# A change to a kernel

A Trainium2 kernel in Tile for eight cores. Each change is traced through the code before it is run; then its result is given, and at the end why.

## The inputs

From the reference program:

~~~python
kernel_name = 'mk_seq_preln_d1_jaxref_r8_2a67a3'
~~~

The reference program's inputs, by name, type and shape, before any split over the cores:

~~~text
L0_attn_x: bfloat16 [1, 2048, 128]
L0_attn_Wq: bfloat16 [128, 128]
L0_attn_bq: bfloat16 [128]
L0_attn_Wk: bfloat16 [128, 128]
L0_attn_bk: bfloat16 [128]
L0_attn_Wv: bfloat16 [128, 128]
L0_attn_bv: bfloat16 [128]
L0_attn_Wo: bfloat16 [128, 128]
L0_attn_bo: bfloat16 [128]
L0_attn_decay_params: bfloat16 [16, 2]
L0_attn_mix_weights: bfloat16 [16, 2]
L0_ffn_Wr: bfloat16 [128, 8]
L0_ffn_br: bfloat16 [8]
L0_ffn_W1: bfloat16 [8, 128, 512]
L0_ffn_b1: bfloat16 [8, 512]
L0_ffn_W2: bfloat16 [8, 512, 128]
L0_ffn_b2: bfloat16 [8, 128]
~~~

## The kernel

This version passes the check below.

~~~python
import numpy as np
import ml_dtypes
import concourse.bass as bass
from concourse import mybir
DT = mybir.dt
BF = DT.bfloat16
F32 = DT.float32
ALU = mybir.AluOpType
AF = mybir.ActivationFunctionType
AX = mybir.AxisListType
ET = mybir.EngineType
PSUM = bass.MemoryType.PSUM
S, E, H, D, NX, FF = 2048, 128, 16, 8, 8, 512
P = 128
RS8 = float(1.0 / np.sqrt(8.0))
def input_shard_spec():
    return {}
def _head(T, g, hh):
    return 2 * (4 * T + g) + hh
def _constants():
    perm = np.zeros((P, 2, P), np.float32)
    hs = np.zeros((32, 2, 2, P), np.float32)
    hmask = np.zeros((P, 2), np.float32)
    hd0 = np.zeros((P, 2, H), np.float32)
    for row in range(P):
        g, hh, n, d = row // 32, (row // 16) % 2, (row // 8) % 2, row % 8
        hmask[row, hh] = 1
        for T in range(2):
            h = _head(T, g, hh)
            perm[h * D + d, T, row] = 1
            hs[h * 2 + n, T, 0, row] = 1
            hs[h * 2 + 1 - n, T, 1, row] = 1
            if d == 0:
                hd0[row, T, h] = 1
    ident = np.eye(P, dtype=np.float32)
    le = np.zeros((P, NX, NX), np.float32)
    for e in range(NX):
        le[:, e, : e + 1] = 1
    c1 = np.concatenate(
        [ident, perm.reshape(P, -1), hmask, hd0.reshape(P, -1), le.reshape(P, -1)], axis=1
    )
    sel = np.zeros((P, 2, 2, P), np.float32)
    for T in range(2):
        for hh in range(2):
            for g in range(4):
                for d in range(D):
                    sel[_head(T, g, hh) * D + d, T, hh, 32 * g + 8 * hh + d] = 1
    et = np.zeros((8, 8), np.float32)
    for pid in range(8):
        for r in range(1, 8):
            et[pid, r] = 256 * (7 - r) if pid + r >= 8 else 256 * (r - 1)
    return hs.reshape(32, -1).astype(ml_dtypes.bfloat16), c1.astype(ml_dtypes.bfloat16), sel.reshape(P, -1).astype(ml_dtypes.bfloat16), et
def kernel(tc, ins, outs):
    nc = tc.nc
    x = ins["L0_attn_x"][0]
    out = outs[0][0]
    hsnp, c1np, selnp, etnp = _constants()
    hsd = nc.inline_tensor(hsnp, name="hsd")
    c1d = nc.inline_tensor(c1np, name="c1d")
    seld = nc.inline_tensor(selnp, name="seld")
    etd = nc.inline_tensor(etnp, name="etd")
    mscr = nc.dram_tensor("mscr", [H, 256], BF, kind="Internal")
    with (
        tc.sbuf_pool(name="c", bufs=1) as cp,
        tc.sbuf_pool(name="w", bufs=2) as wp,
        tc.sbuf_pool(name="pp", bufs=6) as pp,
        tc.tile_pool(name="ps_s", bufs=3, space=PSUM) as pss,
        tc.tile_pool(name="ps_a", bufs=1, space=PSUM) as psa,
        tc.tile_pool(name="ps_m", bufs=1, space=PSUM) as psm,
    ):
        _body(tc, nc, ins, x, out, hsd, c1d, seld, etd, mscr, cp, wp, pp, pss, psa, psm)
def _body(tc, nc, ins, x, out, hsd, c1d, seld, etd, mscr, cp, wp, pp, pss, psa, psm):
    nvec, nact, npe, npool, nsp = nc.vector, nc.scalar, nc.tensor, nc.gpsimd, nc.sync
    def ps_tile(shape, dt=F32, name="pm"):
        return psm.tile(shape, dt, name=name, tag="pm")
    def sp_tile(name="sp"):
        return pss.tile([P, 2, 512], F32, name=name, tag="sp")
    spid = nsp.partition_id()
    xr = [cp.tile([P, 2, E], BF, name=f"x{r}") for r in range(8)]
    def load_x(r):
        b = nsp.snap(((spid + r) & 7) * 256) if r else nsp.snap(spid * 256)
        nsp.dma_start(out=xr[r][:], in_=x[bass.ds(b, 256), :].rearrange("(t p) e -> p t e", p=P))
    NC1 = c1d.shape[1]
    c1 = cp.tile([P, NC1], BF, name="c1")
    dpm = cp.tile([32, 2], BF, name="dpm")
    hs = cp.tile([32, 4, P], BF, name="hs_sel")
    brb = cp.tile([P, 2], BF, name="brb")
    nact.preload_act_table_set("natural_log_exp_and_others")
    et = cp.tile([P, 8], F32, name="et")
    wnat = cp.tile([P, 4, E], BF, name="wnat")
    bcol = cp.tile([P, 1], BF, name="bcol")
    nact.dma_start(out=dpm[:, 0:1], in_=ins["L0_attn_decay_params"].rearrange("h n -> (h n)").unsqueeze(1))
    nact.dma_start(out=dpm[:, 1:2], in_=ins["L0_attn_mix_weights"].rearrange("h n -> (h n)").unsqueeze(1))
    nact.dma_start(out=hs[:], in_=hsd[:, :].rearrange("p (a b) -> p a b", a=4))
    nact.dma_start(out=c1[:], in_=c1d[:, :])
    nact.dma_start(out=wnat[:, 0, :], in_=ins["L0_attn_Wk"][:, :])
    load_x(0)
    npool.dma_start(out=wnat[:, 1, :], in_=ins["L0_attn_Wq"][:, :])
    load_x(1)
    npool.dma_start(out=brb[:, 1:2], in_=ins["L0_attn_bk"][:].unsqueeze(1))
    npool.dma_start(out=brb[:, 0:1], in_=ins["L0_attn_bq"][:].unsqueeze(1))
    load_x(2)
    nsp.dma_start(out=wnat[:, 2, :], in_=ins["L0_attn_Wv"][:, :])
    nsp.dma_start(out=et[:], in_=etd[bass.ds(spid, 1), :].to_broadcast([P, 8]))
    vpid = nvec.partition_id()
    for r in range(3, 8):
        load_x(r)
    nsp.dma_start(out=wnat[:, 3, :], in_=ins["L0_attn_Wo"][:, :])
    nsp.dma_start(out=bcol[:, 0:1], in_=ins["L0_attn_bv"][:].unsqueeze(1))
    sel = cp.tile([P, 2, 2, P], BF, name="sel")
    w1 = cp.tile([P, NX, FF], BF, name="w1")
    w2 = cp.tile([P, NX, 4, E], BF, name="w2")
    wr = cp.tile([P, NX], BF, name="wr")
    brow = cp.tile([1, E + NX], BF, name="brow")
    b1n = cp.tile([32, P], BF, name="b1n")
    b2n = cp.tile([NX, E], BF, name="b2n")
    nsp.dma_start(out=sel[:], in_=seld[:, :].rearrange("p (a b c) -> p a b c", a=2, b=2))
    nsp.dma_start(out=brow[:, 0:E], in_=ins["L0_attn_bo"][:].unsqueeze(0))
    nsp.dma_start(out=brow[:, E : E + NX], in_=ins["L0_ffn_br"][:].unsqueeze(0))
    nsp.dma_start(out=b1n[:], in_=ins["L0_ffn_b1"].rearrange("e (c p) -> (e c) p", p=P))
    nsp.dma_start(out=b2n[:], in_=ins["L0_ffn_b2"][:, :])
    nsp.dma_start(out=wr[:], in_=ins["L0_ffn_Wr"][:, :])
    nsp.dma_start(out=w1[:], in_=ins["L0_ffn_W1"].rearrange("e h f -> h e f"))
    nsp.dma_start(out=w2[:], in_=ins["L0_ffn_W2"].rearrange("e (c p) h -> p e c h", p=P))
    o = 0
    def cslice(n):
        nonlocal o
        r = c1[:, o : o + n]
        o += n
        return r
    ident = cslice(P)
    c_perm = cslice(2 * P)
    c_hmask = cslice(2)
    c_hd0, c_le = cslice(2 * H), cslice(64)
    eps = cp.tile([P, 1], F32, name="eps")
    nvec.memset(eps[:], 1e-5)
    mhalf = cp.tile([P, 2], F32, name="mhalf")
    nvec.memset(mhalf[:], -0.5)
    ones1 = cp.tile([1, P], BF, name="ones1")
    nvec.memset(ones1[:], 1.0)
    it = cp.tile([P, 2, 258], F32, name="it")
    npool.iota(it[:, 0, :], pattern=[[1, 258]], base=0, channel_multiplier=0, allow_small_or_imprecise_dtypes=True)
    npool.iota(it[:, 1, :], pattern=[[-1, 258]], base=257, channel_multiplier=0, allow_small_or_imprecise_dtypes=True)
    def ln_stats(nt, tiles, tag, act=False):
        st = wp.tile([P, nt, 6], F32, name="bst", tag="bst" + tag, bufs=4)
        mv = wp.tile([P, nt, 2], F32, name="bmv", tag="bmv" + tag, bufs=4)
        rs = wp.tile([P, nt], F32, name="rs", tag="rs" + tag, bufs=4)
        for i, t in enumerate(tiles):
            nvec.bn_stats(out=st[:, i, :], in_=t)
            nvec.bn_aggr(out=mv[:, i, :], in_=st[:, i, :])
        if act:
            nact.activation(rs[:], mv[:, :, 1], AF.Ln, bias=eps[:])
            nact.activation(rs[:], rs[:], AF.Exp, scale=-0.5)
        else:
            npool.tensor_scalar(out=rs[:], in0=mv[:, :, 1], scalar1=1e-5, scalar2=None, op0=ALU.add)
            npool.tensor_tensor(out=rs[:], in0=rs[:], in1=mhalf[:, 0:nt], op=ALU.pow)
        return mv, rs
    XN, XT, KT, VT = {}, {}, {}, {}
    def prep_ln(r, fast):
        MV[r] = ln_stats(2, [xr[r][:, i, :] for i in range(2)], "1", act=fast)
        prep_norm(r, nvec if fast else npool)
    MV = {}
    def prep_norm(r, eng):
        mv, rs = MV[r]
        xn = wp.tile([P, 2, E], BF, name="xn", bufs=3)
        for i in range(2):
            eng.tensor_scalar(
                out=xn[:, i, :], in0=xr[r][:, i, :], scalar1=mv[:, i, 0:1], scalar2=rs[:, i : i + 1],
                op0=ALU.subtract, op1=ALU.mult,
            )
        XN[r] = xn
    def prep_xt(r, act=False):
        xT = cp.tile([P, 256], BF, name=f"xT{r}")
        pt = ps_tile([P, 2, P], BF)
        for i in range(2):
            npe.transpose(pt[:, i, :], XN[r][:, i, :], ident)
        if act:
            nact.activation(xT[:], pt[:], AF.Copy)
        else:
            nvec.tensor_copy(xT[:], pt[:])
        XT[r] = xT
    def prep_k(r):
        kt = cp.tile([P, 2, 256], BF, name=f"kt{r}")
        ps = ps_tile([P, 2, 256])
        side = nvec.snap(((vpid + r) & 8) >> 3)
        for T in range(2):
            npe.matmul(ps[:, T, :], wkT[:, T, :], XT[r][:], start=True, stop=True)
        for T in range(2):
            nvec.scalar_tensor_tensor(
                out=kt[:, T, :], in0=ps[:, T, :], scalar=brw[:, 1, T : T + 1],
                in1=tab[:, T, bass.ds(side, 1), 1:257].rearrange("p o f -> p (o f)"), op0=ALU.add, op1=ALU.mult,
            )
        KT[r] = kt
    def prep_v(r):
        vt = cp.tile([P, 2, NX, 32], BF, name=f"vt{r}")
        npool.memset(vt[:, :, :, 16:32], 1.0)
        ps = ps_tile([P, 2, P])
        for i in range(2):
            npe.matmul(ps[:, i, :], XT[r][:, i * P : i * P + P], wvT[:], start=True, stop=True)
        nvec.tensor_copy(vt[:, :, :, 0:16], ps[:].rearrange("p t (a b) -> p t a b", a=8))
        VT[r] = vt
    wkT = cp.tile([P, 2, P], BF, name="wkT")
    wqT = cp.tile([P, 2, P], BF, name="wqT")
    wvT = cp.tile([P, P], BF, name="wvT")
    dpc = cp.tile([P, 2], F32, name="dpc")
    lnp = cp.tile([P, 2], F32, name="lnp")
    tab = cp.tile([P, 2, 2, 258], BF, name="tab")
    mx = cp.tile([P, 2], F32, name="mx")
    md = cp.tile([P, 2, 2], F32, name="md")
    me = cp.tile([P, 2, 2], F32, name="me")
    msum = cp.tile([P, 2], F32, name="msum")
    mix = cp.tile([P, 2], F32, name="mix")
    mixs = cp.tile([P, 2], F32, name="mixs")
    brw = cp.tile([P, 2, 2], F32, name="brw")
    bqm = cp.tile([P, 2], F32, name="bqm")
    hm = cp.tile([P, 2], F32, name="hm")
    sc = cp.tile([P, 2, 8], F32, name="sc")
    ksp = cp.tile([P, 2, 2, P], BF, name="ksp")
    q0m = cp.tile([P, 2, 256], BF, name="q0m")
    qsp = cp.tile([P, 2, 2, 2, P], BF, name="qsp")
    def special_k(ch, T):
        ko = P if ch == 0 else 0
        tb = tab[:, T, 0, 1:129] if ch == 0 else tab[:, T, 1, 129:257]
        nvec.scalar_tensor_tensor(
            out=ksp[:, ch, T, :], in0=kb_[:, T, ko : ko + P], scalar=brw[:, 1, T : T + 1], in1=tb,
            op0=ALU.add, op1=ALU.mult,
        )
    def special_q(ch):
        t = wp.tile([P, 2, P], BF, name="qst")
        tb = tab[:, :, 1, 130:258] if ch == 0 else tab[:, :, 0, 0:128]
        nvec.tensor_tensor(out=t[:], in0=q0m[:, :, ch * P : ch * P + P], in1=tb, op=ALU.mult)
        for hh in range(2):
            nvec.tensor_scalar(
                out=qsp[:, ch, :, hh, :], in0=t[:], scalar1=hm[:, hh : hh + 1], scalar2=None, op0=ALU.mult
            )
    pro = tc.manual_schedule(engines={ET.PE, ET.Activation, ET.DVE})
    pro.__enter__()
    dvp = ps_tile([P, 2, 2, 2])
    for T in range(2):
        for w in range(2):
            npe.matmul(dvp[:, T, w, :], hs[:, 2 * T + w, :], dpm[:], start=True, stop=True)
    dv = cp.tile([P, 2, 2, 2], F32, name="dv")
    nvec.tensor_copy(dv[:], dvp[:])
    nvec.tensor_scalar(out=dpc[:], in0=dv[:, :, 0, 0], scalar1=0.01, scalar2=0.9999, op0=ALU.max, op1=ALU.min)
    nact.activation(lnp[:], dpc[:], AF.Ln)
    nact.activation(tab[:, 0, :, :], it[:], AF.Exp, scale=lnp[:, 0:1])
    MV[0] = ln_stats(2, [xr[0][:, i, :] for i in range(2)], "1", act=True)
    wps = sp_tile("wps")
    npe.matmul(wps[:, 0, 0:256], wnat[:, 0, :], c_perm[:], start=True, stop=True)
    npe.matmul(wps[:, 1, 0:256], wnat[:, 1, :], c_perm[:], start=True, stop=True)
    nvec.tensor_copy(wkT[:], wps[:, 0, 0:256].rearrange("p (a b) -> p a b", a=2))
    nact.activation(wqT[:], wps[:, 1, 0:256].rearrange("p (a b) -> p a b", a=2), AF.Copy)
    bps = ps_tile([P, 2, 2])
    for T in range(2):
        npe.matmul(bps[:, T, :], c_perm[:, T * P : T * P + P], brb[:], start=True, stop=True)
    prep_norm(0, nvec)
    nvec.tensor_copy(brw[:].rearrange("p a t -> p t a"), bps[:])
    nvec.tensor_tensor(out=mx[:], in0=dv[:, :, 0, 1], in1=dv[:, :, 1, 1], op=ALU.max)
    nvec.tensor_tensor(out=md[:], in0=dv[:, :, :, 1], in1=mx[:].unsqueeze(2).to_broadcast([P, 2, 2]), op=ALU.subtract)
    nact.activation(me[:], md[:], AF.Exp)
    prep_xt(0, act=True)
    nact.activation(tab[:, 1, :, :], it[:], AF.Exp, scale=lnp[:, 1:2])
    nvec.tensor_tensor(out=msum[:], in0=me[:, :, 0], in1=me[:, :, 1], op=ALU.add)
    nvec.reciprocal(msum[:], msum[:])
    nvec.tensor_tensor(out=mix[:], in0=me[:, :, 0], in1=msum[:], op=ALU.mult)
    nvec.tensor_scalar(out=mixs[:], in0=mix[:], scalar1=RS8, scalar2=None, op0=ALU.mult)
    nvec.tensor_tensor(out=bqm[:], in0=brw[:, 0, :], in1=mixs[:], op=ALU.mult)
    nvec.tensor_copy(hm[:], c_hmask)
    MV[1] = ln_stats(2, [xr[1][:, i, :] for i in range(2)], "1", act=True)
    qb_, kb_ = sp_tile("qb"), sp_tile("kb")
    for T in range(2):
        npe.matmul(qb_[:, T, 0:256], wqT[:, T, :], XT[0][:], start=True, stop=True)
    for T in range(2):
        npe.matmul(kb_[:, T, 0:256], wkT[:, T, :], XT[0][:], start=True, stop=True)
    nact.activation(q0m[:, 1, :], qb_[:, 1, 0:256], AF.Identity, scale=mixs[:, 1:2], bias=bqm[:, 1:2])
    nvec.tensor_scalar(
        out=q0m[:, 0, :], in0=qb_[:, 0, 0:256], scalar1=brw[:, 0, 0:1], scalar2=mixs[:, 0:1], op0=ALU.add, op1=ALU.mult
    )
    special_k(0, 0)
    special_q(0)
    special_k(0, 1)
    npe.matmul(wps[:, 0, 256:384], wnat[:, 2, :], ident[:], start=True, stop=True)
    nact.activation(wvT[:], wps[:, 0, 256:384], AF.Copy)
    for T in range(2):
        nact.activation(sc[:, T, :], et[:], AF.Exp, scale=lnp[:, T : T + 1])
    prep_norm(1, nvec)
    kown = cp.tile([P, 2, 256], BF, name="kown")
    def own_k():
        nvec.tensor_scalar(
            out=kown[:, 0, :], in0=kb_[:, 0, 0:256], scalar1=brw[:, 1, 0:1], scalar2=None, op0=ALU.add
        )
        nvec.tensor_scalar(
            out=kown[:, 1, :], in0=kb_[:, 1, 0:256], scalar1=brw[:, 1, 1:2], scalar2=None, op0=ALU.add
        )
    def special_k1():
        nvec.tensor_tensor(out=ksp[:, 1, :, :], in0=kown[:, :, 0:P], in1=tab[:, :, 1, 129:257], op=ALU.mult)
    qT = cp.tile([P, 2, 2, 2, 2, P], BF, name="qT")
    qd = cp.tile([P, 2, 2, 2, P], BF, name="qd")
    def q_sides(ch):
        qs = wp.tile([P, 2, 2, P], BF, name="qs")
        for side in range(2):
            o2 = ch * P + (2 if side == 0 else 0)
            nvec.tensor_tensor(
                out=qs[:, side, :, :], in0=q0m[:, :, ch * P : ch * P + P], in1=tab[:, :, 1 - side, o2 : o2 + P], op=ALU.mult
            )
        for hh in range(2):
            nvec.tensor_scalar(
                out=qT[:, ch, :, :, hh, :], in0=qs[:], scalar1=hm[:, hh : hh + 1], scalar2=None, op0=ALU.mult
            )
    def q_diag(ch):
        for hh in range(2):
            nvec.tensor_scalar(
                out=qd[:, ch, :, hh, :], in0=q0m[:, :, ch * P : ch * P + P], scalar1=hm[:, hh : hh + 1],
                scalar2=None, op0=ALU.mult,
            )
    QS = {}
    def make_q(ch, r):
        side = nvec.snap(((vpid + r) & 8) >> 3)
        t = wp.tile([P, 2, 2, P], BF, name="qsel", tag="qsel", bufs=3)
        for T in range(2):
            nvec.tensor_scalar(
                out=t[:, T, :, :], in0=qT[:, ch, bass.ds(side, 1), T, :, :].rearrange("p o b c -> p (o b) c"),
                scalar1=sc[:, T, r : r + 1], scalar2=None, op0=ALU.mult,
            )
        QS[ch, r] = t
    dmsk = cp.tile([P, H, P], BF, name="dmsk")
    def diag_mask():
        hd = cp.tile([P, 2, H], BF, name="hd")
        for T in range(2):
            nvec.tensor_scalar(
                out=hd[:, T, :], in0=c_hd0[:, T * H : T * H + H], scalar1=mix[:, T : T + 1], scalar2=None, op0=ALU.mult
            )
        ps = ps_tile([H, P])
        for T in range(2):
            npe.matmul(ps[:], hd[:, T, :], tab[:, T, 0, 0:P], start=(T == 0), stop=(T == 1))
        mext = cp.tile([H, 256], BF, name="mext")
        nvec.tensor_copy(mext[:, 127:255], ps[:])
        nvec.tensor_copy(mext[:, 0:127], ps[:, 127:0:-1])
        nvec.memset(mext[:, 255:256], 0.0)
        nsp.dma_start(out=mscr[:, :], in_=mext[:])
        nsp.dma_start(out=dmsk[:], in_=bass.AP(mscr, 0, [[1, P], [256, H], [1, P]]))
    woT = cp.tile([P, P], BF, name="woT")
    woP = cp.tile([P, 2, 2, E], BF, name="woP")
    bvb = cp.tile([P, P], BF, name="bvb")
    b1T = cp.tile([P, 32], F32, name="b1T")
    def wo_a():
        ps = ps_tile([P, P])
        npe.matmul(ps[:], wnat[:, 3, :], ident[:], start=True, stop=True)
        nvec.tensor_copy(woT[:], ps[:])
        npool.tensor_copy(bvb[:], bcol[:, 0:1].to_broadcast([P, P]))
    def wo_b():
        ps = ps_tile([P, 2, 2, E])
        for T in range(2):
            for hh in range(2):
                npe.matmul(ps[:, T, hh, :], sel[:, T, hh, :], woT[:], start=True, stop=True)
        nvec.tensor_copy(woP[:], ps[:])
    def b1_t():
        ps = ps_tile([P, 32], BF)
        npe.transpose(ps[:], b1n[:], ident[0:32, 0:32])
        nvec.tensor_copy(b1T[:], ps[:])
    SP, PT = {}, {}
    accs = {}
    def operands(ch, kb):
        r, kk = kb // 2, kb % 2
        if r:
            return KT[r][:, :, kk * P : kk * P + P], QS[ch, r]
        if kb == ch:
            return kown[:, :, kk * P : kk * P + P], qd[:, ch, :, :, :]
        return ksp[:, ch, :, :], qsp[:, ch, :, :, :]
    def emit_s(ch, kb):
        kt, qv = operands(ch, kb)
        a, b = sp_tile(), sp_tile()
        for T in range(2):
            for g in range(4):
                sl = slice(32 * g, 32 * g + 32)
                npe.matmul(
                    (a, b)[g // 2][:, g % 2, T * 256 : T * 256 + 256], kt[sl, T, :], qv[sl, T, :, :], start=True, stop=True
                )
        SP[ch, kb] = (a, b)
    def emit_e(ch, kb):
        res = []
        for half in range(2):
            sp = SP[ch, kb][half]
            pt = pp.tile([P, 2, 2, 2, P], BF, name="pt")
            if kb == ch:
                sm = wp.tile([P, 2, 2, 2, P], F32, name="sm")
                for gg in range(2):
                    g = 2 * half + gg
                    mk = dmsk[:].rearrange("p (t g h) i -> p t g h i", t=2, g=4)[:, :, g, :, ::-1]
                    nvec.tensor_tensor(
                        out=sm[:, gg, :, :, :], in0=sp[:, gg, :].rearrange("p (t h q) -> p t h q", t=2, h=2), in1=mk, op=ALU.mult
                    )
                nact.activation(pt[:], sm[:], AF.Exp)
            else:
                nact.activation(pt[:].rearrange("p a b c d -> p a (b c d)"), sp[:], AF.Exp)
            res.append(pt)
        PT[ch, kb] = res
    def emit_pv(ch, kb, first, last):
        r, kk = kb // 2, kb % 2
        if first:
            acc_t = psa.tile([P, 512], F32, name="acc")
            accs[ch] = acc_t
        acc = accs[ch]
        for T in range(2):
            for g in range(4):
                npe.matmul(
                    acc[32 * g : 32 * g + 32, T * 256 : T * 256 + 256], VT[r][:, kk, 4 * T + g, :],
                    PT[ch, kb][g // 2][:, g % 2, T, :, :],
                    start=(first and T == 0), stop=last, skip_group_check=True,
                )
    res = cp.tile([P, 2, E], BF, name="res")
    st8 = {}
    def mid_a(ch):
        acc = accs[ch]
        ssh = wp.tile([P, 512], F32, name="ssh")
        rsh = wp.tile([P, 512], F32, name="rsh")
        osb = wp.tile([P, 512], BF, name="osb")
        nvec.stream_shuffle(ssh[:], acc[:], [16] * 32)
        nvec.reciprocal(rsh[:], ssh[:])
        nvec.tensor_tensor(out=osb[:], in0=acc[:], in1=rsh[:], op=ALU.mult)
        st8["osb", ch] = osb
    def mid_b(ch):
        osb = st8["osb", ch]
        ps = ps_tile([P, E])
        npe.matmul(ps[:], ones1[:], brow[:, 0:E], start=True, stop=False)
        npe.matmul(ps[:], bvb[:], woT[:], start=False, stop=False)
        for i in range(4):
            npe.matmul(ps[:], osb[:, i * P : i * P + P], woP[:, i // 2, i % 2, :], start=False, stop=(i == 3))
        x1 = wp.tile([P, E], F32, name="x1")
        nvec.tensor_tensor(out=x1[:], in0=ps[:], in1=xr[0][:, ch, :], op=ALU.add)
        mv, rs = ln_stats(1, [x1[:]], "2", act=(ch == 1))
        xn2 = wp.tile([P, E], BF, name="xn2")
        nvec.tensor_scalar(
            out=xn2[:], in0=x1[:], scalar1=mv[:, 0, 0:1], scalar2=rs[:, 0:1], op0=ALU.subtract, op1=ALU.mult
        )
        st8["x1", ch], st8["xn2", ch] = x1, xn2
    def mid_c(ch):
        pt = ps_tile([P, P], BF)
        npe.transpose(pt[:], st8["xn2", ch][:], ident)
        xT = wp.tile([P, P], BF, name="xT2")
        nvec.tensor_copy(xT[:], pt[:])
        st8["xT", ch] = xT
    def router_a(ch):
        xT = st8["xT", ch]
        ps = ps_tile([P, NX])
        npe.matmul(ps[:], ones1[:], brow[:, E : E + NX], start=True, stop=False)
        npe.matmul(ps[:], xT[:], wr[:], start=False, stop=True)
        sc4 = wp.tile([P, 4], F32, name="rsc")
        pr = wp.tile([P, NX], F32, name="pr")
        nvec.tensor_reduce(out=sc4[:, 0:1], in_=ps[:], axis=AX.X, op=ALU.max)
        nvec.tensor_scalar(out=sc4[:, 1:2], in0=sc4[:, 0:1], scalar1=-1.0, scalar2=None, op0=ALU.mult)
        st8["rt", ch] = (ps, sc4, pr)
    def router_a2(ch):
        ps, sc4, pr = st8["rt", ch]
        nact.activation(pr[:], ps[:], AF.Exp, bias=sc4[:, 1:2], accum_out=sc4[:, 2:3])
        nvec.reciprocal(sc4[:, 3:4], sc4[:, 2:3])
        nvec.tensor_scalar(out=pr[:], in0=pr[:], scalar1=sc4[:, 3:4], scalar2=None, op0=ALU.mult)
        pj = pr[:].unsqueeze(1).to_broadcast([P, NX, NX])
        pe = pr[:].unsqueeze(2).to_broadcast([P, NX, NX])
        ge = wp.tile([P, NX, NX], F32, name="ge")
        gt = wp.tile([P, NX, NX], F32, name="gt")
        nvec.tensor_tensor(out=ge[:], in0=pj, in1=pe, op=ALU.is_ge)
        nvec.tensor_tensor(out=gt[:], in0=pj, in1=pe, op=ALU.is_gt)
        nvec.tensor_tensor(out=ge[:], in0=ge[:], in1=gt[:], op=ALU.subtract)
        nvec.tensor_tensor(out=ge[:], in0=ge[:], in1=c_le.rearrange("p (a b) -> p a b", a=NX), op=ALU.mult)
        nvec.tensor_tensor(out=ge[:], in0=ge[:], in1=gt[:], op=ALU.add)
        nvec.tensor_tensor(out=gt[:], in0=ge[:], in1=pj, op=ALU.mult)
        cr = wp.tile([P, 2, NX], F32, name="cr")
        nvec.tensor_reduce(out=cr[:, 0, :], in_=gt[:], axis=AX.X, op=ALU.add)
        nvec.tensor_reduce(out=cr[:, 1, :], in_=ge[:], axis=AX.X, op=ALU.add)
        nvec.tensor_scalar(out=cr[:, 0, :], in0=cr[:, 0, :], scalar1=0.8, scalar2=None, op0=ALU.is_lt)
        nvec.scalar_tensor_tensor(out=cr[:, 0, :], in0=cr[:, 1, :], scalar=1.5, in1=cr[:, 0, :], op0=ALU.is_lt, op1=ALU.max)
        gate = wp.tile([P, NX], F32, name="gate")
        nvec.tensor_tensor(out=gate[:], in0=cr[:, 0, :], in1=pr[:], op=ALU.mult)
        gb = wp.tile([P, NX], BF, name="gateb")
        nvec.tensor_copy(gb[:], gate[:])
        st8["gate", ch], st8["gb", ch] = gate, gb
    def router_b(ch):
        pt = ps_tile([NX, P], BF)
        npe.transpose(pt[:], st8["gb", ch][:], ident)
        gT = wp.tile([NX, P], BF, name="gT")
        nvec.tensor_copy(gT[:], pt[:])
        st8["gT", ch] = gT
    def router_c(ch):
        x1 = st8["x1", ch]
        ps = ps_tile([P, E])
        npe.matmul(ps[:], st8["gT", ch][:], b2n[:], start=True, stop=True)
        nvec.tensor_tensor(out=x1[:], in0=ps[:], in1=x1[:], op=ALU.add)
    def ffn_h(ch, e, ps, act):
        xT = st8["xT", ch]
        for c in range(4):
            npe.matmul(ps[:, c * P : c * P + P], w1[:, e, c * P : c * P + P], xT[:], start=True, stop=True)
        hs = wp.tile([P, 4, P], BF, name="hs", tag="hs", bufs=3)
        for c in range(4):
            i = e * 4 + c
            if act and c % 2 == 0:
                nact.activation(hs[:, c, :], ps[:, c * P : c * P + P], AF.Relu, bias=b1T[:, i : i + 1])
            else:
                nvec.tensor_scalar(
                    out=hs[:, c, :], in0=ps[:, c * P : c * P + P], scalar1=b1T[:, i : i + 1], scalar2=0.0, op0=ALU.add, op1=ALU.max
                )
        st8["hs", ch, e] = hs
    def ffn_y(ch, e, ps, last):
        hs, x1, gate = st8["hs", ch, e], st8["x1", ch], st8["gate", ch]
        for c in range(4):
            npe.matmul(ps[:], hs[:, c, :], w2[:, e, c, :], start=(c == 0), stop=(c == 3))
        dst = res[:, ch, :] if last else x1[:]
        nvec.scalar_tensor_tensor(out=dst, in0=ps[:], scalar=gate[:, e : e + 1], in1=x1[:], op0=ALU.mult, op1=ALU.add)
    slots = [(0, 1)] + [(0, 2 * r + j) for r in range(1, 8) for j in range(2)] + [(0, 0), (1, 0)]
    slots += [(1, kb) for kb in range(2, 8)] + [(1, 1)] + [(1, kb) for kb in range(8, 16)]
    pos1, pos2 = {}, {}
    def at(d, n, f):
        d.setdefault(n, []).append(f)
    for r in range(2, 8):
        n = 2 * r - 5
        if n >= 0:
            at(pos1, n, lambda r=r: prep_ln(r, False))
        at(pos1, n + 1, lambda r=r: prep_xt(r))
        at(pos2, n + 1, lambda r=r: prep_k(r))
        at(pos1, n + 2, lambda r=r: make_q(0, r))
        at(pos1, n + 2, lambda r=r: prep_v(r))
    at(pos2, 2, special_k1)
    at(pos1, 3, diag_mask)
    at(pos2, 5, lambda: q_diag(0))
    at(pos2, 7, lambda: q_sides(1))
    at(pos2, 8, lambda: special_q(1))
    at(pos2, 9, lambda: q_diag(1))
    at(pos2, 11, wo_a)
    at(pos2, 13, wo_b)
    at(pos2, 14, b1_t)
    for r in range(1, 8):
        n = slots.index((1, 2 * r)) - 2
        at(pos1, n, lambda r=r: make_q(1, r))
    at(pos2, 17, lambda: mid_a(0))
    at(pos1, 18, lambda: mid_b(0))
    at(pos2, 18, lambda: mid_c(0))
    at(pos1, 19, lambda: router_a(0))
    at(pos2, 19, lambda: router_a2(0))
    at(pos2, 20, lambda: router_b(0))
    at(pos1, 21, lambda: router_c(0))
    for e in range(NX):
        n = 20 + e + (e // 2)
        at(pos1, n, lambda e=e: ffn_h(0, e, ps_tile([P, 512]), False))
        at(pos2, n, lambda e=e: ffn_y(0, e, ps_tile([P, E]), e == NX - 1))
    emit_s(*slots[0])
    prep_xt(1, act=True)
    own_k()
    q_sides(0)
    prep_k(1)
    make_q(0, 1)
    prep_v(0)
    prep_v(1)
    prep_ln(2, False)
    pro.__exit__(None, None, None)
    N = len(slots)
    with tc.manual_schedule(engines={ET.PE, ET.Activation}):
        for n in range(N + 1):
            if n + 1 < N:
                emit_s(*slots[n + 1])
            for f in pos1.get(n, ()):
                f()
            if n < N:
                emit_e(*slots[n])
            if n >= 1:
                ch, kb = slots[n - 1]
                emit_pv(ch, kb, n - 1 in (0, 16), n - 1 in (15, 31))
            for f in pos2.get(n, ()):
                f()
    mid_a(1)
    mid_b(1)
    mid_c(1)
    hp = {}
    for e2 in range(4):
        hp[e2] = sp_tile("hp")
        for j in range(2):
            ffn_h(1, 2 * e2 + j, hp[e2][:, j, :], True)
        if e2 == 0:
            router_a(1)
            router_a2(1)
            router_b(1)
            router_c(1)
        for j in range(2):
            e = 2 * e2 + j
            yp = ps_tile([P, E]) if e % 2 else psa.tile([P, E], F32, name="yacc", tag="acc")
            ffn_y(1, e, yp, e == NX - 1)
    every = cp.tile([P, 8, 2, E], BF, name="every")
    with tc.collective(replica_groups=[list(range(8))], shared_outs=[every[:]], sems=1) as cc:
        (recv,) = cc.sems
        cc.remote_dma_broadcast_einops(
            every[:].rearrange("p r a f -> p r (a f)"), res[:].rearrange("p a f -> p (a f)"), remote_sem=recv,
            repeat="R p f -> S p R f",
        )
        cc.wait_inc(recv, 16, acquire=[every[:]])
    ov = out.rearrange("(r a p) f -> p r a f", r=8, a=2)
    nsp.dma_start(out=ov[:, 0:4], in_=every[:, 0:4])
    nact.dma_start(out=ov[:, 4:8], in_=every[:, 4:8])
~~~

## The check

Each version is built for the chip and then run in the instruction-level simulator with its race detector on. The run must end, and the outputs must be finite and agree with the reference within bounds. A version can fail by a data race, a semaphore race, a deadlock, NaN or inf, wrong values, a read of memory that it has not written, or a refusal by the build. The simulator fills memory that was never written with NaN and refuses most reads of bytes that still belong to an earlier tile. Tile gives a tile its slot at its first write; tiles of one tag take their slots in the order in which the code first writes them, while other ready work may be reordered; a deadlock over slots is found when the kernel is built. The race detector takes semaphore waits and drains, with what follows from them, as order. Queue order serves between TensorE's matmuls and transposes, except in the row-tile case below; on another engine it does not order a compute instruction's write after an earlier compute instruction's read, whatever the distance. It also counts as data races, when nothing orders them, two engines on one PSUM bank and 32-partition quadrant, reads included; two matmuls from different row tiles of one tiling mode into one bank and quadrant; and two Pool instructions in which different Q7 cores both read or both write the same 16 partitions, the cores being counted from each operand's start partition. A wait on an engine's compute instruction covers its earlier compute instructions. Most reads of SBUF or PSUM bytes last written under another tensor's name are refused, padding included.

## Change 1, to the kernel above

~~~diff
--- before.py
+++ after.py
@@ -85,7 +85,6 @@
     dpm = cp.tile([32, 2], BF, name="dpm")
     hs = cp.tile([32, 4, P], BF, name="hs_sel")
     brb = cp.tile([P, 2], BF, name="brb")
-    nact.preload_act_table_set("natural_log_exp_and_others")
     et = cp.tile([P, 8], F32, name="et")
     wnat = cp.tile([P, 4, E], BF, name="wnat")
     bcol = cp.tile([P, 1], BF, name="bcol")
@@ -94,6 +93,7 @@
     nact.dma_start(out=hs[:], in_=hsd[:, :].rearrange("p (a b) -> p a b", a=4))
     nact.dma_start(out=c1[:], in_=c1d[:, :])
     nact.dma_start(out=wnat[:, 0, :], in_=ins["L0_attn_Wk"][:, :])
+    nact.preload_act_table_set("natural_log_exp_and_others")
     load_x(0)
     npool.dma_start(out=wnat[:, 1, :], in_=ins["L0_attn_Wq"][:, :])
     load_x(1)
@@ -218,13 +218,10 @@
     ksp = cp.tile([P, 2, 2, P], BF, name="ksp")
     q0m = cp.tile([P, 2, 256], BF, name="q0m")
     qsp = cp.tile([P, 2, 2, 2, P], BF, name="qsp")
-    def special_k(ch, T):
+    def special_k(ch):
         ko = P if ch == 0 else 0
-        tb = tab[:, T, 0, 1:129] if ch == 0 else tab[:, T, 1, 129:257]
-        nvec.scalar_tensor_tensor(
-            out=ksp[:, ch, T, :], in0=kb_[:, T, ko : ko + P], scalar=brw[:, 1, T : T + 1], in1=tb,
-            op0=ALU.add, op1=ALU.mult,
-        )
+        tb = tab[:, :, 0, 1:129] if ch == 0 else tab[:, :, 1, 129:257]
+        nvec.tensor_tensor(out=ksp[:, ch, :, :], in0=kown[:, :, ko : ko + P], in1=tb, op=ALU.mult)
     def special_q(ch):
         t = wp.tile([P, 2, P], BF, name="qst")
         tb = tab[:, :, 1, 130:258] if ch == 0 else tab[:, :, 0, 0:128]
@@ -243,57 +240,49 @@
     nvec.tensor_copy(dv[:], dvp[:])
     nvec.tensor_scalar(out=dpc[:], in0=dv[:, :, 0, 0], scalar1=0.01, scalar2=0.9999, op0=ALU.max, op1=ALU.min)
     nact.activation(lnp[:], dpc[:], AF.Ln)
+    nvec.tensor_tensor(out=mx[:], in0=dv[:, :, 0, 1], in1=dv[:, :, 1, 1], op=ALU.max)
+    nvec.tensor_tensor(out=md[:], in0=dv[:, :, :, 1], in1=mx[:].unsqueeze(2).to_broadcast([P, 2, 2]), op=ALU.subtract)
+    nact.activation(me[:], md[:], AF.Exp)
     nact.activation(tab[:, 0, :, :], it[:], AF.Exp, scale=lnp[:, 0:1])
     MV[0] = ln_stats(2, [xr[0][:, i, :] for i in range(2)], "1", act=True)
     wps = sp_tile("wps")
+    npe.matmul(wps[:, 1, 0:256], wnat[:, 1, :], c_perm[:], start=True, stop=True)
     npe.matmul(wps[:, 0, 0:256], wnat[:, 0, :], c_perm[:], start=True, stop=True)
-    npe.matmul(wps[:, 1, 0:256], wnat[:, 1, :], c_perm[:], start=True, stop=True)
-    nvec.tensor_copy(wkT[:], wps[:, 0, 0:256].rearrange("p (a b) -> p a b", a=2))
-    nact.activation(wqT[:], wps[:, 1, 0:256].rearrange("p (a b) -> p a b", a=2), AF.Copy)
     bps = ps_tile([P, 2, 2])
     for T in range(2):
         npe.matmul(bps[:, T, :], c_perm[:, T * P : T * P + P], brb[:], start=True, stop=True)
-    prep_norm(0, nvec)
-    nvec.tensor_copy(brw[:].rearrange("p a t -> p t a"), bps[:])
-    nvec.tensor_tensor(out=mx[:], in0=dv[:, :, 0, 1], in1=dv[:, :, 1, 1], op=ALU.max)
-    nvec.tensor_tensor(out=md[:], in0=dv[:, :, :, 1], in1=mx[:].unsqueeze(2).to_broadcast([P, 2, 2]), op=ALU.subtract)
-    nact.activation(me[:], md[:], AF.Exp)
-    prep_xt(0, act=True)
-    nact.activation(tab[:, 1, :, :], it[:], AF.Exp, scale=lnp[:, 1:2])
+    nact.activation(wqT[:], wps[:, 1, 0:256].rearrange("p (a b) -> p a b", a=2), AF.Copy)
     nvec.tensor_tensor(out=msum[:], in0=me[:, :, 0], in1=me[:, :, 1], op=ALU.add)
     nvec.reciprocal(msum[:], msum[:])
     nvec.tensor_tensor(out=mix[:], in0=me[:, :, 0], in1=msum[:], op=ALU.mult)
     nvec.tensor_scalar(out=mixs[:], in0=mix[:], scalar1=RS8, scalar2=None, op0=ALU.mult)
+    prep_norm(0, nvec)
+    nvec.tensor_copy(brw[:].rearrange("p a t -> p t a"), bps[:])
     nvec.tensor_tensor(out=bqm[:], in0=brw[:, 0, :], in1=mixs[:], op=ALU.mult)
+    nvec.tensor_copy(wkT[:], wps[:, 0, 0:256].rearrange("p (a b) -> p a b", a=2))
+    prep_xt(0, act=True)
+    nact.activation(tab[:, 1, :, :], it[:], AF.Exp, scale=lnp[:, 1:2])
     nvec.tensor_copy(hm[:], c_hmask)
     MV[1] = ln_stats(2, [xr[1][:, i, :] for i in range(2)], "1", act=True)
-    qb_, kb_ = sp_tile("qb"), sp_tile("kb")
-    for T in range(2):
-        npe.matmul(qb_[:, T, 0:256], wqT[:, T, :], XT[0][:], start=True, stop=True)
-    for T in range(2):
-        npe.matmul(kb_[:, T, 0:256], wkT[:, T, :], XT[0][:], start=True, stop=True)
-    nact.activation(q0m[:, 1, :], qb_[:, 1, 0:256], AF.Identity, scale=mixs[:, 1:2], bias=bqm[:, 1:2])
+    qk, k0p, q1p = sp_tile("qk"), sp_tile("k0p"), psa.tile([P, 512], F32, name="q1p", tag="acc")
+    kown = cp.tile([P, 2, 256], BF, name="kown")
+    npe.matmul(qk[:, 0, 0:256], wqT[:, 0, :], XT[0][:], start=True, stop=True)
+    npe.matmul(q1p[:, 0:256], wqT[:, 1, :], XT[0][:], start=True, stop=True)
+    npe.matmul(k0p[:, 0, 0:256], wkT[:, 0, :], XT[0][:], start=True, stop=True)
+    npe.matmul(qk[:, 1, 0:256], wkT[:, 1, :], XT[0][:], start=True, stop=True)
     nvec.tensor_scalar(
-        out=q0m[:, 0, :], in0=qb_[:, 0, 0:256], scalar1=brw[:, 0, 0:1], scalar2=mixs[:, 0:1], op0=ALU.add, op1=ALU.mult
+        out=q0m[:, 0, :], in0=qk[:, 0, 0:256], scalar1=brw[:, 0, 0:1], scalar2=mixs[:, 0:1], op0=ALU.add, op1=ALU.mult
     )
-    special_k(0, 0)
+    nact.activation(q0m[:, 1, :], q1p[:, 0:256], AF.Identity, scale=mixs[:, 1:2], bias=bqm[:, 1:2])
+    nvec.tensor_scalar(out=kown[:, 0, :], in0=k0p[:, 0, 0:256], scalar1=brw[:, 1, 0:1], scalar2=None, op0=ALU.add)
+    nact.activation(kown[:, 1, :], qk[:, 1, 0:256], AF.Identity, bias=brw[:, 1, 1:2])
     special_q(0)
-    special_k(0, 1)
+    special_k(0)
     npe.matmul(wps[:, 0, 256:384], wnat[:, 2, :], ident[:], start=True, stop=True)
     nact.activation(wvT[:], wps[:, 0, 256:384], AF.Copy)
     for T in range(2):
         nact.activation(sc[:, T, :], et[:], AF.Exp, scale=lnp[:, T : T + 1])
-    prep_norm(1, nvec)
-    kown = cp.tile([P, 2, 256], BF, name="kown")
-    def own_k():
-        nvec.tensor_scalar(
-            out=kown[:, 0, :], in0=kb_[:, 0, 0:256], scalar1=brw[:, 1, 0:1], scalar2=None, op0=ALU.add
-        )
-        nvec.tensor_scalar(
-            out=kown[:, 1, :], in0=kb_[:, 1, 0:256], scalar1=brw[:, 1, 1:2], scalar2=None, op0=ALU.add
-        )
-    def special_k1():
-        nvec.tensor_tensor(out=ksp[:, 1, :, :], in0=kown[:, :, 0:P], in1=tab[:, :, 1, 129:257], op=ALU.mult)
+    prep_norm(1, npool)
     qT = cp.tile([P, 2, 2, 2, 2, P], BF, name="qT")
     qd = cp.tile([P, 2, 2, 2, P], BF, name="qd")
     def q_sides(ch):
@@ -377,20 +366,25 @@
                     (a, b)[g // 2][:, g % 2, T * 256 : T * 256 + 256], kt[sl, T, :], qv[sl, T, :, :], start=True, stop=True
                 )
         SP[ch, kb] = (a, b)
-    def emit_e(ch, kb):
+    SM = {}
+    def emit_mask(ch, kb):
+        for half in range(2):
+            sp = SP[ch, kb][half]
+            sm = wp.tile([P, 2, 2, 2, P], F32, name="sm")
+            for gg in range(2):
+                g = 2 * half + gg
+                mk = dmsk[:].rearrange("p (t g h) i -> p t g h i", t=2, g=4)[:, :, g, :, ::-1]
+                nvec.tensor_tensor(
+                    out=sm[:, gg, :, :, :], in0=sp[:, gg, :].rearrange("p (t h q) -> p t h q", t=2, h=2), in1=mk, op=ALU.mult
+                )
+            SM[ch, half] = sm
+    def emit_e(ch, kb, held=False):
         res = []
         for half in range(2):
             sp = SP[ch, kb][half]
-            pt = pp.tile([P, 2, 2, 2, P], BF, name="pt")
+            pt = (cp if held else pp).tile([P, 2, 2, 2, P], BF, name=f"pth{half}" if held else "pt")
             if kb == ch:
-                sm = wp.tile([P, 2, 2, 2, P], F32, name="sm")
-                for gg in range(2):
-                    g = 2 * half + gg
-                    mk = dmsk[:].rearrange("p (t g h) i -> p t g h i", t=2, g=4)[:, :, g, :, ::-1]
-                    nvec.tensor_tensor(
-                        out=sm[:, gg, :, :, :], in0=sp[:, gg, :].rearrange("p (t h q) -> p t h q", t=2, h=2), in1=mk, op=ALU.mult
-                    )
-                nact.activation(pt[:], sm[:], AF.Exp)
+                nact.activation(pt[:], SM[ch, half][:], AF.Exp)
             else:
                 nact.activation(pt[:].rearrange("p a b c d -> p a (b c d)"), sp[:], AF.Exp)
             res.append(pt)
@@ -506,28 +500,31 @@
             npe.matmul(ps[:], hs[:, c, :], w2[:, e, c, :], start=(c == 0), stop=(c == 3))
         dst = res[:, ch, :] if last else x1[:]
         nvec.scalar_tensor_tensor(out=dst, in0=ps[:], scalar=gate[:, e : e + 1], in1=x1[:], op0=ALU.mult, op1=ALU.add)
-    slots = [(0, 1)] + [(0, 2 * r + j) for r in range(1, 8) for j in range(2)] + [(0, 0), (1, 0)]
+    slots = [(0, 1), (1, 0)] + [(0, 2 * r + j) for r in range(1, 8) for j in range(2)] + [(0, 0)]
     slots += [(1, kb) for kb in range(2, 8)] + [(1, 1)] + [(1, kb) for kb in range(8, 16)]
+    N = len(slots)
     pos1, pos2 = {}, {}
     def at(d, n, f):
         d.setdefault(n, []).append(f)
+    at(pos1, 0, lambda: prep_v(0))
+    at(pos2, 0, lambda: prep_k(1))
+    at(pos2, 0, lambda: q_sides(0))
+    at(pos2, 0, lambda: make_q(0, 1))
+    at(pos1, 1, lambda: prep_v(1))
     for r in range(2, 8):
-        n = 2 * r - 5
-        if n >= 0:
-            at(pos1, n, lambda r=r: prep_ln(r, False))
-        at(pos1, n + 1, lambda r=r: prep_xt(r))
-        at(pos2, n + 1, lambda r=r: prep_k(r))
-        at(pos1, n + 2, lambda r=r: make_q(0, r))
-        at(pos1, n + 2, lambda r=r: prep_v(r))
-    at(pos2, 2, special_k1)
-    at(pos1, 3, diag_mask)
-    at(pos2, 5, lambda: q_diag(0))
-    at(pos2, 7, lambda: q_sides(1))
-    at(pos2, 8, lambda: special_q(1))
-    at(pos2, 9, lambda: q_diag(1))
-    at(pos2, 11, wo_a)
-    at(pos2, 13, wo_b)
-    at(pos2, 14, b1_t)
+        n = 2 * r - 3
+        at(pos1, n - 1, lambda r=r: prep_ln(r, False))
+        at(pos1, n, lambda r=r: prep_xt(r))
+        at(pos2, n, lambda r=r: prep_k(r))
+        at(pos1, n + 1, lambda r=r: make_q(0, r))
+        at(pos1, n + 1, lambda r=r: prep_v(r))
+    at(pos2, 4, diag_mask)
+    at(pos2, 6, lambda: q_diag(0))
+    at(pos2, 8, lambda: q_sides(1))
+    at(pos2, 10, lambda: q_diag(1))
+    at(pos2, 12, wo_a)
+    at(pos2, 14, wo_b)
+    at(pos2, 13, b1_t)
     for r in range(1, 8):
         n = slots.index((1, 2 * r)) - 2
         at(pos1, n, lambda r=r: make_q(1, r))
@@ -539,33 +536,30 @@
     at(pos2, 20, lambda: router_b(0))
     at(pos1, 21, lambda: router_c(0))
     for e in range(NX):
-        n = 20 + e + (e // 2)
+        n = 21 + e + (e // 4)
         at(pos1, n, lambda e=e: ffn_h(0, e, ps_tile([P, 512]), False))
         at(pos2, n, lambda e=e: ffn_y(0, e, ps_tile([P, E]), e == NX - 1))
     emit_s(*slots[0])
-    prep_xt(1, act=True)
-    own_k()
-    q_sides(0)
-    prep_k(1)
-    make_q(0, 1)
-    prep_v(0)
-    prep_v(1)
-    prep_ln(2, False)
+    special_k(1)
+    special_q(1)
+    prep_xt(1)
+    for n in range(N + 1):
+        if n < N and slots[n][0] == slots[n][1]:
+            emit_mask(*slots[n])
+        if n + 1 < N:
+            emit_s(*slots[n + 1])
+        for f in pos1.get(n, ()):
+            f()
+        if n < N:
+            emit_e(*slots[n], held=(n == 1))
+        if n >= 1 and n != 2:
+            ch, kb = slots[n - 1]
+            if n == 18:
+                emit_pv(1, 0, True, False)
+            emit_pv(ch, kb, n == 1, n in (17, N))
+        for f in pos2.get(n, ()):
+            f()
     pro.__exit__(None, None, None)
-    N = len(slots)
-    with tc.manual_schedule(engines={ET.PE, ET.Activation}):
-        for n in range(N + 1):
-            if n + 1 < N:
-                emit_s(*slots[n + 1])
-            for f in pos1.get(n, ()):
-                f()
-            if n < N:
-                emit_e(*slots[n])
-            if n >= 1:
-                ch, kb = slots[n - 1]
-                emit_pv(ch, kb, n - 1 in (0, 16), n - 1 in (15, 31))
-            for f in pos2.get(n, ()):
-                f()
     mid_a(1)
     mid_b(1)
     mid_c(1)
~~~

### Trace

1. The diff, in order.
   - The table preload on the Activation queue moves behind five DMA issues.
   - `special_k` takes both T from `kown` instead of PSUM.
   - The prologue is reordered. The mix softmax moves earlier, `wps[:, 1]` is written before `wps[:, 0]`, and `wkT` is copied later.
   - Q and K go to `qk`, `k0p` (tag "sp") and `q1p` (tag "acc"). `kown` is made here, half by Activation, and `prep_norm(1)` goes to Pool.
   - The mask moves from `emit_e` to `emit_mask`, and slot 1 gets held tiles `pth0`/`pth1` in `cp`.
   - Slot (1,0) moves to index 1, and the `pos1`/`pos2` tables are renumbered.
   - The main loop now runs inside `pro`, so DVE is in manual order as well. PV of (1,0) is postponed to n = 18.

2. Preload. The first ACTIVATE is `lnp`, emitted after the moved line on the same queue. The DMA issues in front of it use no table. Closed.

3. Python names. `special_k` closes over `kown`, which is assigned before the first call, `special_k(0)`. `kb_`, `own_k` and `special_k1` have no remaining user. `N` is set before the tables and the loop. For ch = 1, `ko` = 0 and the table is `tab[:, :, 1, 129:257]`, [128,2,128], as the removed `special_k1` had. For ch = 0, `ko` = 128 and the table is 1:129, as before.

4. Does the prologue close a cycle over the single "pm" slot?
   - PE order is `dvp`, `wps[:,1]`, `wps[:,0]`, `bps`, the transposes of `prep_xt(0)`.
   - `bps` waits for the `dv` copy, the first DVE instruction here. The transposes wait for the `brw` copy, which stands before `prep_xt(0)` in code.
   - DVE reaches `brw` after `msum`, which needs `me` on Activation, and after `prep_norm(0)`, which needs `rs`. Activation runs `lnp`, `me`, `tab[:,0]`, `rs`, `wqT`. `me` needs `md`, which DVE does before bn_stats, and `wqT` needs `wps[:,1]`, already issued.
   - Every wait points to something earlier in code, so no cycle exists.

5. Operands and banks of the new tiles.
   - `qk[:,0]` is read by DVE and `qk[:,1]` by Activation. Each [2,512] fp32 half is one 2 KiB bank, so they are separate banks. `k0p[:,0]` goes to DVE and `q1p` to Activation, in two others.
   - The Trainium skill's PSUM page makes two engines on one bank and quadrant an error. Within `wps`, bank 0 is read by DVE for `wkT` and later written at 256:384. Those share a bank, but the copy is traced before the matmul, and Tile serializes same-bank pairs of two engines within a tensor.
   - `k0p[:,1]` is neither written nor read. `kown[:,1]` uses Identity with an fp32 [128,1] bias from `brw`, written earlier by DVE. Both halves of `kown` precede `special_k(0)`.
   - `prep_norm(1, npool)` touches only SBUF, so Pool never sees PSUM.

6. Slots of "sp" (three of two banks). The first writes are `wps`, `qk`, `k0p`, a0, b0, a1, b1.
   - Between them a0, b0 and a1 take the slots of `wps`, `qk` and `k0p`: `wps` is released by the `wvT` activation, which is before `emit_s(0,1)`, `qk` is read by `q0m` and `kown`, and `k0p` is read by DVE.
   - b1, written at n = 0, needs a0 released by exp(0,1), which is later in code. Does this lock? Activation is a separate queue. Between `emit_s(n+1)` and `emit_e(n)`, `pos1` holds no Activation work: `prep_xt` copies on DVE, `prep_ln` uses Pool, `ffn_h` has act False. So exp half 0 depends only on work issued before `emit_s(n+1)` and runs while PE waits.
   - Middle trip n = 16: (0,0) is masked. DVE's `emit_mask` comes before `emit_s` of slot 17, and DVE's earlier work needs only PE work of iteration 15 or before. a17 needs b15 (exp at n = 15), and b17 needs a16 (mask). The same holds at n = 23 with (1,1). `sm` has two bufs: the second pair waits for exp(16), long done.

7. Slots of "acc". `q1p` is freed by the `q0m[:,1]` activation before PV at n = 1 writes accs[0]. For ch 0, first is n == 1 and last is n = 17, slot 16 = (0,0). `mid_a(0)` at `pos2` 17 reads it. At n = 18 `emit_pv(1, 0, True, False)` allocates accs[1], then slot 17 = (1,2) adds. At n = 32 = N, slot 31 = (1,15) stops. n = 2 skips only slot 1, so every block is added exactly once: sixteen per channel. Is a start lost? T = 0 starts on each of the four quadrants; T = 1 has other columns with bits clear and overwrites. Closed.

8. `pt` tiles. Slot 1 lives in `cp` under distinct names, 2 KiB each, until n = 18, outside the six-buffer rotation. exp(n) otherwise needs PV of slot n-3 at iteration n-2, earlier on PE. At n = 4 the tile of slot 0 was read at n = 1. Growth of 4 KiB leaves SBUF far from full.

9. Is each operand made before its read?
   - Slot 2r is emitted at n = 2r-1. `prep_ln` is at 2r-4, `prep_xt` and `prep_k` at 2r-3, `make_q` and `prep_v` at 2r-2, PV at 2r+1. For r = 2: 0, 1, 1, 2, emitted at 3. For r = 7: 10, 11, 11, 12, emitted at 13.
   - r = 1: `prep_xt(1)` is before the loop, `prep_k(1)`, `q_sides(0)`, `make_q(0,1)` are in `pos2` 0, and slot 2 is emitted at n = 1. `prep_v(0)` is in `pos1` 0, PV at n = 1.
   - (1,0) at n = 0 needs `ksp[:,1]` and `qsp[:,1]`, made just before the loop.
   - `q_diag(0)` at 6, used at 15; `q_diag(1)` at 10, used at 22. `diag_mask` at 4, used at 16. `q_sides(1)` at 8; `make_q(1,1)` at 15, used at 16; `make_q(1,4)` at 22, used at 23. "qsel" with three bufs: `make_q(1,1)` needs the r = 5 tile, last read at n = 10.

10. "pm" in the loop, with DVE now in order. Each helper copies its tile out before the next helper's matmul, except `router_a`, whose tile lives until `router_a2` at `pos2` 19. No other pm user lies between: `pos1` 19 has only `make_q(1,3)` besides, and FFN starts at 21. `router_c` precedes `ffn_h(0,0)` at 21, so x1 is updated in order, and gates are ready since 19. Trips are 21 to 24 and 26 to 29, and `res[:,0]` is written at 29, within N.

11. Row tiles. `emit_s` puts g = 0..3 into four different banks. A slot's next row-tiled writer follows its reader's release, so no two row tiles meet unsynchronised in one bank.

12. Forecast. No fault was met. Rounding `kown` to bf16 before the decay product adds one bf16 rounding to two blocks, which is small. The riskiest new access is b(n+1) waiting on exp(n) with DVE also in fixed order; it closes because `emit_mask` precedes `emit_s` and no Activation work stands before `emit_e`. A pass is expected.

Verdict before the run: it passes the check (chance of passing: 86 in 100).

### Result

The version passed the check.

## Why change 1 passed

A near version deadlocked:

~~~text
concourse.bass_interp.DeadlockException: Deadlock detected!
Tile sp_1169 (needed by I-1172, InstMatmult from kernel.py::365) is waiting for a slot of tag 'sp' (without tag= or offset=, a tile's tag is its name) of pool 'ps_s' (bufs=3); all of that tag's slots are held by sp_1127, sp_1128, sp_1168.
If the tiles on a line above must be live at the same time, raise bufs= for their tag or give some of them another tag.
Core 0, ins I-1173, InstMatmult from kernel.py::365 deadlocked waiting for instruction I-1172, InstMatmult from kernel.py::365 to start in instruction I-1173
[cut]
~~~

From that version to this one:

~~~diff
--- before.py
+++ after.py
@@ -367,4 +367,16 @@
                 )
         SP[ch, kb] = (a, b)
+    SM = {}
+    def emit_mask(ch, kb):
+        for half in range(2):
+            sp = SP[ch, kb][half]
+            sm = wp.tile([P, 2, 2, 2, P], F32, name="sm")
+            for gg in range(2):
+                g = 2 * half + gg
+                mk = dmsk[:].rearrange("p (t g h) i -> p t g h i", t=2, g=4)[:, :, g, :, ::-1]
+                nvec.tensor_tensor(
+                    out=sm[:, gg, :, :, :], in0=sp[:, gg, :].rearrange("p (t h q) -> p t h q", t=2, h=2), in1=mk, op=ALU.mult
+                )
+            SM[ch, half] = sm
     def emit_e(ch, kb, held=False):
         res = []
@@ -373,12 +385,5 @@
             pt = (cp if held else pp).tile([P, 2, 2, 2, P], BF, name=f"pth{half}" if held else "pt")
             if kb == ch:
-                sm = wp.tile([P, 2, 2, 2, P], F32, name="sm")
-                for gg in range(2):
-                    g = 2 * half + gg
-                    mk = dmsk[:].rearrange("p (t g h) i -> p t g h i", t=2, g=4)[:, :, g, :, ::-1]
-                    nvec.tensor_tensor(
-                        out=sm[:, gg, :, :, :], in0=sp[:, gg, :].rearrange("p (t h q) -> p t h q", t=2, h=2), in1=mk, op=ALU.mult
-                    )
-                nact.activation(pt[:], sm[:], AF.Exp)
+                nact.activation(pt[:], SM[ch, half][:], AF.Exp)
             else:
                 nact.activation(pt[:].rearrange("p a b c d -> p a (b c d)"), sp[:], AF.Exp)
@@ -540,4 +545,6 @@
     prep_xt(1)
     for n in range(N + 1):
+        if n < N and slots[n][0] == slots[n][1]:
+            emit_mask(*slots[n])
         if n + 1 < N:
             emit_s(*slots[n + 1])
~~~

The risk lies at a diagonal slot, where DVE, now in fixed order, both frees an "sp" slot and serves the FFN. `slots` puts (1,1) at index 23, and `n = 21 + e + (e // 4)` puts `ffn_h(0, 2)` into `pos1` at 23.

The near version multiplied by the mask inside `emit_e`, after `emit_s` of slot 24 and after `pos1`. Tile b of slot 24 then needs tile a of slot 23, which the mask multiply reads. In DVE order that multiply stands behind the bias/ReLU of `ffn_h`. That needs `ffn_h`'s matmuls, and they stand on PE behind the matmul waiting for b.

The message fits: a matmul of `emit_s` wants sp_1169 while sp_1127, sp_1128 and sp_1168 hold all three slots; likely a and b of slot 23 and a of slot 24. The message names no trip, but the other diagonal, n = 16, has no `pos1` work.

Here `emit_mask(*slots[n])` precedes `emit_s(*slots[n + 1])`, so the multiply waits only for earlier PE work. The rule comes from the code and message: three slots per tag, fixed queue order.

The passing kernel also put `ffn_h(0, 2)` at 23 with the mask in `emit_e`; its main loop's `manual_schedule(engines={ET.PE, ET.Activation})` left DVE free to reorder.

On a chip. No chip run of this version is shown, and a pass in the simulator leaves that open.

The trace in hindsight. The forecast was right. Step 6 decided it: "DVE's `emit_mask` comes before `emit_s` of slot 17", extended to n = 23, and step 12 names that line as the closing one. Step 6 worked n = 16, where `pos1` is empty; it did not name `ffn_h(0, 2)` at 23, the work that closes the near version's cycle.

Step 12 is false in "adds one bf16 rounding to two blocks". Only block (0,1) gains it: the removed `special_k1` already built `ksp[:, 1]` from the bf16 `kown`.

The result settles the slot orders of steps 4, 6 and 10 at build, and that the extra rounding stays within the check's bounds.

To carry over. When an engine joins a manual schedule, check each of its reads that frees a PSUM slot: no earlier instruction in that engine's order may need matmuls issued behind the matmul waiting for the slot.
